# First full version: a four-layer GNN with residual layer norms, using one-hot matmul segment sums, a fallback for wide edge groups, and hand-placed semaphores on all five engines

A Trainium2 kernel in raw Bass, reviewed for correctness before it was run.

## The reference

~~~python
import numpy as np
import jax
import jax.numpy as jnp
def _softmax(x, axis=-1):
    return jax.nn.softmax(x, axis=axis)
def _gelu(x):
    return jax.nn.gelu(x, approximate=True)
def _silu(x):
    return jax.nn.silu(x)
def _sigmoid(x):
    return jax.nn.sigmoid(x)
def _layernorm(x, axis=-1, eps=1e-05):
    m = jnp.mean(x, axis=axis, keepdims=True)
    v = jnp.var(x, axis=axis, keepdims=True)
    return (x - m) / jnp.sqrt(v + eps)
def _scatter_add(tgt, idx, src, axis=0):
    return tgt.at[idx].add(src)
def _segment_sum(src, seg, n):
    return jax.ops.segment_sum(src, seg, n)
kernel_name = 'mk_gnn_resnorm_d4_gnn_r8_74e9ff'
def setup_inputs(seed: int=0):
    np.random.seed(seed)
    _w = jnp.asarray
    def _rec_inputs():
        import jax
        import jax.numpy as jnp
        _gk = jax.random.key(seed)
        x = -0.000202 + 1 * jax.random.normal(jax.random.fold_in(_gk, 1), (12500, 64), jnp.float32)
        _s = jax.random.randint(jax.random.fold_in(_gk, 2), (200000,), 0, 12500, jnp.int32)
        _d = jax.random.randint(jax.random.fold_in(_gk, 3), (200000,), 0, 12500, jnp.int32)
        _loop = jnp.arange(12500, dtype=jnp.int32)
        src = jnp.concatenate([_s, _d, _loop])
        dst = jnp.concatenate([_d, _s, _loop])
        _o = jnp.argsort(dst, stable=True)
        src = src[_o]
        dst = dst[_o]
        edge_weight = jax.random.uniform(jax.random.fold_in(_gk, 13), (412500,), jnp.float32, 0.0, 0.999999)
        return (x, src, dst, edge_weight)
    x, src, dst, edge_weight = _rec_inputs()
    def _L0_gnn_setup():
        import jax, jax.numpy as jnp
        import numpy as np
        V = 12500
        E = 200000
        C_IN = 64
        C_OUT = 64
        key = jax.random.key(seed)
        k1, k2, k3, k4, k5 = jax.random.split(key, 5)
        features = jax.random.normal(k1, (V, C_IN), dtype=jnp.float32)
        src = jax.random.randint(k2, (E,), 0, V, dtype=jnp.int32)
        tgt = jnp.sort(jax.random.randint(k3, (E,), 0, V, dtype=jnp.int32))
        W = jax.random.normal(k4, (C_OUT, 2 * C_IN), dtype=jnp.float32) * (1.0 / np.sqrt(2 * C_IN))
        b = jax.random.normal(k5, (C_OUT,), dtype=jnp.float32) * 0.01
        return {'features': features, 'src': src, 'tgt': tgt, 'W': W, 'b': b}
    _L0_gnn_all = _L0_gnn_setup()
    _L0_gnn_in = {k: v for k, v in _L0_gnn_all.items() if k in ('W', 'b')}
    del _L0_gnn_all
    def _L1_gnn_setup():
        import jax, jax.numpy as jnp
        import numpy as np
        N_NODES = 12500
        N_EDGES = 200000
        C_IN = 64
        C_OUT = 64
        FILL = 2.0
        key = jax.random.key(seed)
        k1, k2, k3, k4 = jax.random.split(key, 4)
        x = jax.random.normal(k1, (N_NODES, C_IN), dtype=jnp.float32)
        edge_index = jax.random.randint(k2, (2, N_EDGES), 0, N_NODES, dtype=jnp.int64)
        edge_weight = jax.random.uniform(k3, (N_EDGES,), dtype=jnp.float32)
        W = jax.random.normal(k4, (C_IN, C_OUT), dtype=jnp.float32) / np.sqrt(C_IN)
        b = jnp.zeros((C_OUT,), dtype=jnp.float32)
        return {'x': x, 'edge_index': edge_index, 'edge_weight': edge_weight, 'W': W, 'b': b}
    _L1_gnn_all = _L1_gnn_setup()
    _L1_gnn_in = {k: v for k, v in _L1_gnn_all.items() if k in ('W', 'b')}
    del _L1_gnn_all
    def _L2_gnn_setup():
        import jax, jax.numpy as jnp
        import numpy as np
        N_NODES = 6250
        N_EDGES = 100000
        D_IN = 64
        D_OUT = 64
        key = jax.random.key(seed)
        k1, k2, k3, k4 = jax.random.split(key, 4)
        feat = jax.random.normal(k1, (N_NODES, D_IN), dtype=jnp.float32)
        limit = float(np.sqrt(6.0 / (D_IN + D_OUT)))
        weight = jax.random.uniform(k2, (D_IN, D_OUT), dtype=jnp.float32, minval=-limit, maxval=limit)
        bias = jnp.zeros((D_OUT,), dtype=jnp.float32)
        src = jax.random.randint(k3, (N_EDGES,), 0, N_NODES, dtype=jnp.int32)
        dst = jax.random.randint(k4, (N_EDGES,), 0, N_NODES, dtype=jnp.int32)
        return {'feat': feat, 'weight': weight, 'bias': bias, 'src': src, 'dst': dst}
    _L2_gnn_all = _L2_gnn_setup()
    _L2_gnn_in = {k: v for k, v in _L2_gnn_all.items() if k in ('weight', 'bias')}
    del _L2_gnn_all
    def _L3_gnn_setup():
        import jax, jax.numpy as jnp
        import numpy as np
        N_NODES = 12500
        N_EDGES = 125000
        DIM = 64
        key = jax.random.key(seed)
        k1, k2, k3, k4, k5, k6 = jax.random.split(key, 6)
        ego_embed = jax.random.normal(k1, (N_NODES, DIM), dtype=jnp.float32)
        edge_val = jax.random.uniform(k2, (N_EDGES,), dtype=jnp.float32)
        edge_src = jax.random.randint(k3, (N_EDGES,), 0, N_NODES, dtype=jnp.int32)
        edge_dst = jax.random.randint(k4, (N_EDGES,), 0, N_NODES, dtype=jnp.int32)
        lim = float(np.sqrt(6.0 / (DIM + DIM)))
        W_gc = jax.random.uniform(k5, (DIM, DIM), minval=-lim, maxval=lim, dtype=jnp.float32)
        W_bi = jax.random.uniform(k6, (DIM, DIM), minval=-lim, maxval=lim, dtype=jnp.float32)
        b_gc = jnp.zeros((DIM,), dtype=jnp.float32)
        b_bi = jnp.zeros((DIM,), dtype=jnp.float32)
        return {'ego_embed': ego_embed, 'edge_val': edge_val, 'W_gc': W_gc, 'b_gc': b_gc, 'W_bi': W_bi, 'b_bi': b_bi, 'edge_src': edge_src, 'edge_dst': edge_dst}
    _L3_gnn_all = _L3_gnn_setup()
    _L3_gnn_in = {k: v for k, v in _L3_gnn_all.items() if k in ('W_gc', 'b_gc', 'W_bi', 'b_bi')}
    del _L3_gnn_all
    return {'x': x, 'src': src, 'dst': dst, 'edge_weight': edge_weight, 'L0_gnn_W': _L0_gnn_in['W'], 'L0_gnn_b': _L0_gnn_in['b'], 'L1_gnn_W': _L1_gnn_in['W'], 'L1_gnn_b': _L1_gnn_in['b'], 'L2_gnn_weight': _L2_gnn_in['weight'], 'L2_gnn_bias': _L2_gnn_in['bias'], 'L3_gnn_W_gc': _L3_gnn_in['W_gc'], 'L3_gnn_b_gc': _L3_gnn_in['b_gc'], 'L3_gnn_W_bi': _L3_gnn_in['W_bi'], 'L3_gnn_b_bi': _L3_gnn_in['b_bi']}
def reference(x, src, dst, edge_weight, L0_gnn_W, L0_gnn_b, L1_gnn_W, L1_gnn_b, L2_gnn_weight, L2_gnn_bias, L3_gnn_W_gc, L3_gnn_b_gc, L3_gnn_W_bi, L3_gnn_b_bi):
    import jax
    import jax.numpy as jnp
    def _L0_gnn_ref(features, src, tgt, W, b):
        import jax, jax.numpy as jnp
        import numpy as np
        V = 12500
        E = 200000
        C_IN = 64
        C_OUT = 64
        num_v = features.shape[0]
        local = features[tgt]
        nbr = features[src]
        x = jnp.concatenate([local, nbr - local], axis=-1)
        y = jnp.einsum('ec,oc->eo', x, W) + b
        s = jax.ops.segment_sum(y, tgt, num_segments=num_v)
        cnt = jax.ops.segment_sum(jnp.ones((y.shape[0],), y.dtype), tgt, num_segments=num_v)
        cnt = cnt[:, None]
        return jnp.where(cnt > 0, s / jnp.maximum(cnt, 1.0), 0.0)
    def _L1_gnn_ref(x, edge_index, edge_weight, W, b):
        import jax, jax.numpy as jnp
        import numpy as np
        N_NODES = 12500
        N_EDGES = 200000
        C_IN = 64
        C_OUT = 64
        FILL = 2.0
        N = x.shape[0]
        src, dst = (edge_index[0], edge_index[1])
        loop = jnp.arange(N)
        src_f = jnp.concatenate([src, loop])
        dst_f = jnp.concatenate([dst, loop])
        w_f = jnp.concatenate([edge_weight, jnp.full((N,), FILL, dtype=x.dtype)])
        deg = jax.ops.segment_sum(w_f, dst_f, num_segments=N)
        dinv = jnp.where(deg > 0, jax.lax.rsqrt(deg), jnp.zeros_like(deg))
        norm = dinv[src_f] * w_f * dinv[dst_f]
        xw = x @ W
        msg = xw[src_f] * norm[:, None]
        out = jax.ops.segment_sum(msg, dst_f, num_segments=N) + b
        return jnp.tanh(out)
    def _L2_gnn_ref(feat, weight, bias, src, dst):
        import jax, jax.numpy as jnp
        import numpy as np
        N_NODES = 6250
        N_EDGES = 100000
        D_IN = 64
        D_OUT = 64
        n = feat.shape[0]
        deg = jax.ops.segment_sum(jnp.ones_like(dst, dtype=feat.dtype), dst, num_segments=n)
        norm = jnp.clip(deg, 1.0) ** (-0.5)
        h = feat * norm[:, None]
        agg = jax.ops.segment_sum(h[src], dst, num_segments=n)
        rst = agg @ weight
        rst = rst * norm[:, None] + bias
        return rst
    def _L3_gnn_ref(ego_embed, edge_val, W_gc, b_gc, W_bi, b_bi, edge_src, edge_dst):
        import jax, jax.numpy as jnp
        import numpy as np
        N_NODES = 12500
        N_EDGES = 125000
        DIM = 64
        n = ego_embed.shape[0]
        msgs = edge_val[:, None] * ego_embed[edge_src]
        neighbor_embed = jax.ops.segment_sum(msgs, edge_dst, num_segments=n)
        add_embed = jax.nn.leaky_relu((ego_embed + neighbor_embed) @ W_gc.T + b_gc)
        wise_embed = jax.nn.leaky_relu(ego_embed * neighbor_embed @ W_bi.T + b_bi)
        return add_embed + wise_embed
    edge_index = jnp.stack([src, dst])
    x = _layernorm(x + _L0_gnn_ref(x, src, dst, L0_gnn_W, L0_gnn_b), axis=-1)
    x = _layernorm(x + _L1_gnn_ref(x, edge_index, edge_weight, L1_gnn_W, L1_gnn_b), axis=-1)
    x = _layernorm(x + _L2_gnn_ref(x, L2_gnn_weight, L2_gnn_bias, src, dst), axis=-1)
    x = _layernorm(x + _L3_gnn_ref(x, edge_weight, L3_gnn_W_gc, L3_gnn_b_gc, L3_gnn_W_bi, L3_gnn_b_bi, src, dst), axis=-1)
    return x
_drawn_inputs = setup_inputs
def setup_inputs(seed=0):
    import zlib
    import numpy as np
    out = dict(_drawn_inputs(seed))
    spreads = {'L1_gnn_b': (0.0, 0.1),
     'L2_gnn_bias': (0.0, 0.1),
     'L3_gnn_b_gc': (0.0, 0.443),
     'L3_gnn_b_bi': (0.0, 0.45)}
    factors = {}
    for name, (base, spread) in spreads.items():
        noise = np.random.default_rng([zlib.crc32(name.encode()), seed]).standard_normal(out[name].shape)
        drawn = base * np.exp(spread * noise) if base else spread * noise
        out[name] = jnp.asarray(drawn.astype(out[name].dtype))
    for name, factor in factors.items():
        out[name] = (out[name] * factor).astype(out[name].dtype)
    return out
~~~

## The kernel

A first version; none has passed the check yet.

The kernel runs four graph layers over destination-sorted edges. Each pass gathers source rows in groups of 2048 edges, builds a one-hot match of each edge against a 128-node window, and lets TensorE sum rows by node into PSUM, which VectorE adds into a node-indexed SBUF accumulator. A second phase handles nodes in 14 batches of 896: stage, transpose, multiply by the weights, add the residual, layer-normalise, and store the table the next pass gathers from. Loads and buffers alternate over two slots, and a runtime flag selects a slower path for groups whose nodes do not fit one window.

~~~python
import concourse.bass as bass
from concourse import mybir
from contextlib import ExitStack
F32 = mybir.dt.float32
I32 = mybir.dt.int32
U32 = mybir.dt.uint32
ALU = mybir.AluOpType
ACT = mybir.ActivationFunctionType
AX = mybir.AxisListType
P = 128
CHUNKS = 16
EDGE, GCN, NORM, BI = range(4)
WEIGHTED = (False, True, False, True)
EPS = 1e-5
SLOPE = 0.01
FILL = 2.0
def held(engine, value):
    return value if isinstance(value, int) else engine.to_reg(value)
class Chain:
    def __init__(self, engine, sem):
        self.engine, self.sem, self.base, self.k, self.turn, self.each = engine, sem, 0, 0, 0, 0
    def value(self):
        return self.base + self.turn * self.each + self.k if self.each else self.base + self.k
    def step(self, instruction):
        self.k += 1
        instruction.then_inc(self.sem, 1)
        self.engine.wait_ge(self.sem, self.value())
    def enter(self, turn, each):
        self.base, self.k, self.turn, self.each = self.base + self.k, 0, turn, each
    def leave(self, turns):
        assert self.k == self.each, (self.k, self.each)
        self.base, self.k, self.each = self.base + turns * self.each, 0, 0
def build(nc, x, src, dst, edge_weight, w0, b0, w1, b1, w2, b2, w_gc, b_gc, w_bi, b_bi, out):
    V, D = x.shape
    E = src.shape[0]
    GROUP = P * CHUNKS
    FULL = E // GROUP
    REST = E - FULL * GROUP
    TAIL_C = max(c for c in range(1, CHUNKS + 1) if REST % c == 0 and REST // c <= P)
    TAIL_P = REST // TAIL_C
    assert REST and TAIL_P <= P and FULL % 2 == 1
    NG = FULL + 1
    PAIRS = (FULL - 1) // 2
    TILES = -(-V // P)
    TB = 7
    NB = TILES // TB
    assert TILES == NB * TB and NB % 2 == 0
    VP = TILES * P
    BATCH = TB * P
    SR = D + 2
    tables = [x] + [nc.dram_tensor(f"table_{n}", (VP, D), F32, kind="Internal").ap() for n in (GCN, NORM, BI)]
    biases = (b0, b1, b2, b_gc, b_bi)
    with ExitStack() as ctx:
        def sb(name, shape, dt=F32):
            return ctx.enter_context(nc.sbuf_tensor(name, shape, dt))
        def ps(name, shape):
            return ctx.enter_context(nc.psum_tensor(name, shape, F32))
        def sem(name):
            return ctx.enter_context(nc.semaphore(name))
        src_ix = [sb(f"src_ix{s}", [P, CHUNKS], U32) for s in (0, 1)]
        dst_ix = [sb(f"dst_ix{s}", [P, CHUNKS], I32) for s in (0, 1)]
        weight = [sb(f"weight{s}", [P, CHUNKS]) for s in (0, 1)]
        first = [sb(f"first{s}", [P, 1], I32) for s in (0, 1)]
        offset = [sb(f"offset{s}", [P, CHUNKS]) for s in (0, 1)]
        match = [sb(f"match{s}", [P, CHUNKS, P]) for s in (0, 1)]
        rows = [sb(f"rows{s}", [P, CHUNKS, SR]) for s in (0, 1)]
        part = [ps(f"part{s}", [SR, P]) for s in (0, 1)]
        sums = sb("sums", [SR, VP + P])
        nodes = sb("nodes", [P, TILES, D])
        gcn_scale = sb("gcn_scale", [P, TILES])
        gcn_loop = sb("gcn_loop", [P, TILES])
        norm_scale = sb("norm_scale", [P, TILES])
        sums_b = [sb(f"sums_b{s}", [SR, BATCH]) for s in (0, 1)]
        nodes_b = [sb(f"nodes_b{s}", [P, TB, D]) for s in (0, 1)]
        feats_b = [sb(f"feats_b{s}", [D, BATCH]) for s in (0, 1)]
        prod_b = [sb(f"prod_b{s}", [D, BATCH]) for s in (0, 1)]
        result = [sb(f"result{s}", [P, TB, D]) for s in (0, 1)]
        work = sb("work", [P, TB, D])
        work2 = sb("work2", [P, TB, D])
        small = sb("small", [P, 8, 2 * TB])
        feats_ps = ps("feats_ps", [D, 1024])
        first_ps = ps("first_ps", [P, TB, SR])
        second_ps = ps("second_ps", [P, TB, D])
        ident = sb("ident", [P, P])
        iota_sb = sb("iota_sb", [P, P])
        iota = ps("iota", [P, P])
        ones = sb("ones", [P, 1])
        bias = sb("bias", [P, len(biases), D])
        w0_sb = sb("w0_sb", [D, 2, D])
        w0_own = sb("w0_own", [D, D])
        w0_sums = sb("w0_sums", [SR, SR])
        w1_sb = sb("w1_sb", [D, D])
        w2_sb = sb("w2_sb", [D, D])
        w_gc_sb = sb("w_gc_sb", [D, D])
        w_bi_sb = sb("w_bi_sb", [D, D])
        top = sb("top", [P, CHUNKS])
        low = sb("low", [P, CHUNKS])
        spread = sb("spread", [P, 4])
        flag = sb("flag", [1, 1], I32)
        outside = sb("outside", [P, CHUNKS, 2])
        s_loaded = [sem(f"s_loaded{s}") for s in (0, 1)]
        s_rows = [[sem(f"s_rows{n}_{s}") for s in (0, 1)] for n in range(4)]
        s_wcol = sem("s_wcol")
        s_offset = sem("s_offset")
        s_spread = sem("s_spread")
        s_equal = sem("s_equal")
        s_match = sem("s_match")
        s_part = sem("s_part")
        s_added = sem("s_added")
        s_cleared = sem("s_cleared")
        s_flag = sem("s_flag")
        s_out_ps = sem("s_out_ps")
        s_const = sem("s_const")
        s_nodes = sem("s_nodes")
        s_mem = sem("s_mem")
        s_ident = sem("s_ident")
        s_iota = sem("s_iota")
        s_prep = sem("s_prep")
        s_chain = sem("s_chain")
        s_staged = [sem(f"s_staged{n}") for n in range(4)]
        s_turned = [sem(f"s_turned{n}") for n in range(4)]
        s_feats = [sem(f"s_feats{n}") for n in range(4)]
        s_prods = [sem(f"s_prods{n}") for n in range(4)]
        s_taken = [sem(f"s_taken{n}") for n in range(4)]
        s_root_in = [sem(f"s_root_in{n}") for n in range(4)]
        s_root = [sem(f"s_root{n}") for n in range(4)]
        s_result = [sem(f"s_result{n}") for n in range(4)]
        s_stored = [[sem(f"s_stored{n}_{s}") for s in (0, 1)] for n in range(4)]
        r_loaded = [sem(f"r_loaded{n}") for n in range(4)]
        r_rows = [[sem(f"r_rows{n}_{j}") for j in (0, 1)] for n in range(4)]
        r_match = [sem(f"r_match{n}") for n in range(4)]
        r_part = [sem(f"r_part{n}") for n in range(4)]
        r_added = [sem(f"r_added{n}") for n in range(4)]
        block = ctx.enter_context(nc.Block())
        def shape_of(g):
            return (TAIL_P, TAIL_C) if isinstance(g, int) and g == FULL else (P, CHUNKS)
        def edges_of(array, g):
            p, c = shape_of(g)
            return array[bass.ds(g * GROUP, p * c)].rearrange("(p c) -> p c", c=c)
        def load_group(sp, g, s, loaded):
            p, c = shape_of(g)
            sp.dma_start(src_ix[s][0:p, 0:c].bitcast(I32), edges_of(src, g)).then_inc(loaded, 16)
            sp.dma_start(dst_ix[s][0:p, 0:c], edges_of(dst, g)).then_inc(loaded, 16)
            sp.dma_start(weight[s][0:p, 0:c], edges_of(edge_weight, g)).then_inc(loaded, 16)
            sp.dma_start(first[s][:, :], dst[bass.ds(g * GROUP, 1)].partition_broadcast(P)).then_inc(loaded, 16)
        LOADS = 4 * 16
        PER_SLOT = NG // 2
        ROOTS = (2, 2, 1, 1)
        SLOW = ((2, 5), (3, 4), (2, 4), (3, 4))
        @block.sync
        def _(sp):
            full_tiles = V // P
            with nc.allow_non_contiguous_dma(reason="weights are transposed and biases repeated once"):
                for n in range(4):
                    def load(g, s):
                        if not (isinstance(g, int) and n * NG + g < 2):
                            sp.wait_ge(s_added, n * NG - 1 + g)
                        load_group(sp, g, s, s_loaded[s])
                    load(0, 0)
                    load(1, 1)
                    if n == 0:
                        sp.dma_start(w0_sb[:, 0, :], w0[:, 0:D].rearrange("o c -> c o")).then_inc(s_const, 16)
                        sp.dma_start(w0_sb[:, 1, :], w0[:, D:2 * D].rearrange("o c -> c o")).then_inc(s_const, 16)
                        sp.dma_start(w1_sb[:, :], w1).then_inc(s_const, 16)
                        sp.dma_start(w2_sb[:, :], w2).then_inc(s_const, 16)
                        sp.dma_start(w_gc_sb[:, :], w_gc.rearrange("o c -> c o")).then_inc(s_const, 16)
                        sp.dma_start(w_bi_sb[:, :], w_bi.rearrange("o c -> c o")).then_inc(s_const, 16)
                        for k, b in enumerate(biases):
                            sp.dma_start(bias[:, k, :], b.partition_broadcast(P)).then_inc(s_const, 16)
                        sp.wait_ge(s_mem, 1)
                        sp.dma_start(nodes[:, 0:full_tiles, :],
                                     x[0:full_tiles * P, :].rearrange("(t p) f -> p t f", p=P)).then_inc(s_nodes, 16)
                        sp.dma_start(nodes[0:V - full_tiles * P, full_tiles, :],
                                     x[full_tiles * P:V, :]).then_inc(s_nodes, 16)
                    with sp.Fori(1, PAIRS) as i:
                        load(2 * i, 0)
                        load(2 * i + 1, 1)
                    load(FULL - 1, 0)
                    load(FULL, 1)
                    sp.wait_ge(s_flag, 1)
                    outside_any = sp.value_load(flag[0:1, 0:1], min_val=0, max_val=P)
                    with sp.If(outside_any > 0):
                        def reload(g, done):
                            sp.wait_ge(r_added[n], done)
                            load_group(sp, g, 0, r_loaded[n])
                        sp.wait_ge(s_added, (n + 1) * NG)
                        load_group(sp, 0, 0, r_loaded[n])
                        with sp.Fori(1, FULL) as g:
                            reload(g, g * TILES)
                        reload(FULL, FULL * TILES)
                    def store(b, s):
                        sp.wait_ge(s_result[n], b + 1)
                        sp.dma_start(tables[n + 1][bass.ds(b * BATCH, BATCH), :].rearrange("(t p) f -> p t f", p=P)
                                     if n < BI else
                                     out[bass.ds(b * BATCH, BATCH), :].rearrange("(t p) f -> p t f", p=P),
                                     result[s][:, :, :]).then_inc(s_stored[n][s], 16)
                    with sp.Fori(0, NB // 2 - 1) as i:
                        store(2 * i, 0)
                        store(2 * i + 1, 1)
                    store(NB - 2, 0)
                    if n < BI:
                        store(NB - 1, 1)
                    else:
                        at = (NB - 1) * BATCH
                        whole = (V - at) // P
                        sp.wait_ge(s_result[n], NB)
                        sp.dma_start(out[at:at + whole * P, :].rearrange("(t p) f -> p t f", p=P),
                                     result[1][:, 0:whole, :]).then_inc(s_stored[n][1], 16)
                        sp.dma_start(out[at + whole * P:V, :],
                                     result[1][0:V - at - whole * P, whole, :]).then_inc(s_stored[n][1], 16)
                sp.wait_ge(s_stored[BI][0], 16 * (NB // 2))
                sp.wait_ge(s_stored[BI][1], 16 * (NB // 2 + 1))
        @block.gpsimd
        def _(pool):
            nc.gpsimd.memset(ident[:, :], 0.0).then_inc(s_ident, 1)
            nc.gpsimd.iota(iota_sb[:, :], pattern=[[1, P]], base=0, channel_multiplier=0,
                           allow_small_or_imprecise_dtypes=True).then_inc(s_iota, 1)
            pool.wait_ge(s_ident, 1)
            nc.gpsimd.affine_select(out=ident[:, :], in_=ident[:, :], compare_op=ALU.not_equal, fill=1.0,
                                    base=0, pattern=[[-1, P]], channel_multiplier=1).then_inc(s_ident, 1)
            def gather(n, g, s, sems, single=False):
                p, c = shape_of(g)
                for j in range(c):
                    pool.indirect_dma_start(
                        rows[s][0:p, j, 0:D], None, tables[n][:, :],
                        bass.IndirectOffsetOnAxis(ap=src_ix[s][0:p, j:j + 1], axis=0),
                    ).then_inc(sems[j % len(sems)], 16)
            for n in range(4):
                def table_ready():
                    if n:
                        for s in (0, 1):
                            pool.wait_ge(s_stored[n - 1][s], 16 * (NB // 2))
                    else:
                        pool.wait_ge(s_ident, 2)
                def gather_group(g, s):
                    table_ready()
                    pool.wait_ge(s_loaded[s], LOADS * (n + 1) * PER_SLOT)
                    gather(n, g, s, [s_rows[n][s]])
                with pool.Fori(0, PAIRS) as i:
                    for s in (0, 1):
                        loads = held(pool, i * LOADS + LOADS * (n * PER_SLOT + 1))
                        table_ready()
                        pool.wait_ge(s_loaded[s], loads)
                        gather(n, None, s, [s_rows[n][s]])
                gather_group(FULL - 1, 0)
                gather_group(FULL, 1)
                pool.wait_ge(s_flag, 1)
                outside_any = pool.value_load(flag[0:1, 0:1], min_val=0, max_val=P)
                with pool.If(outside_any > 0):
                    with pool.Fori(0, FULL) as g:
                        loads = held(pool, g * LOADS + LOADS)
                        table_ready()
                        pool.wait_ge(r_loaded[n], loads)
                        gather(n, None, 0, r_rows[n])
                    pool.wait_ge(r_loaded[n], NG * LOADS)
                    gather(n, FULL, 0, r_rows[n])
        @block.scalar
        def _(act):
            act.wait_ge(s_iota, 1)
            nc.scalar.activation(iota[:, :], iota_sb[:, :], ACT.Copy).then_inc(s_iota, 1)
            act.wait_ge(s_mem, 3)
            def weight_column(g, s, uses):
                p, c = shape_of(g)
                act.wait_ge(s_loaded[s], uses)
                nc.scalar.activation(rows[s][0:p, 0:c, D + 1], weight[s][0:p, 0:c], ACT.Copy).then_inc(s_wcol, 1)
            with act.Fori(0, PAIRS) as i:
                weight_column(None, 0, i * LOADS + LOADS)
                weight_column(None, 1, i * LOADS + LOADS)
            weight_column(FULL - 1, 0, PER_SLOT * LOADS)
            weight_column(FULL, 1, PER_SLOT * LOADS)
            for n in range(4):
                act.wait_ge(s_added, (n + 1) * NG)
                act.wait_ge(s_flag, 1)
                outside_any = act.value_load(flag[0:1, 0:1], min_val=0, max_val=P)
                with act.If(outside_any > 0):
                    act.wait_ge(r_added[n], NG * TILES)
                height = SR if n == EDGE else D
                turned = n != NORM
                if n == EDGE:
                    act.wait_ge(s_nodes, 32)
                def stage(b, s):
                    nc.scalar.activation(sums_b[s][0:height, :], sums[0:height, bass.ds(b * BATCH, BATCH)],
                                         ACT.Copy).then_inc(s_staged[n], 1)
                    if turned:
                        nc.scalar.activation(nodes_b[s][:, :, :], nodes[:, bass.ds(b * TB, TB), :],
                                             ACT.Copy).then_inc(s_staged[n], 1)
                def roots(b, s):
                    if n in (EDGE, GCN):
                        act.wait_ge(s_turned[n], b + 1)
                        nc.scalar.activation(feats_b[s][:, :], feats_ps[:, 0:BATCH], ACT.Copy).then_inc(s_feats[n], 1)
                    if n == EDGE:
                        act.wait_ge(s_root_in[n], b * 2 + 1)
                        nc.scalar.activation(small[:, 3, :], small[:, 2, :], ACT.Sqrt).then_inc(s_root[n], 1)
                    if n == GCN:
                        act.wait_ge(s_root_in[n], b * 2 + 1)
                        nc.scalar.activation(work2[:, :, :], work[:, :, :], ACT.Tanh).then_inc(s_root[n], 1)
                    act.wait_ge(s_root_in[n], b * ROOTS[n] + ROOTS[n])
                    nc.scalar.activation(small[:, 7, 0:TB], small[:, 6, 0:TB], ACT.Sqrt).then_inc(s_root[n], 1)
                stage(0, 0)
                with act.Fori(0, NB // 2 - 1) as i:
                    stage(2 * i + 1, 1)
                    roots(2 * i, 0)
                    stage(2 * i + 2, 0)
                    roots(2 * i + 1, 1)
                stage(NB - 1, 1)
                roots(NB - 2, 0)
                roots(NB - 1, 1)
        @block.vector
        def _(dve):
            chain = Chain(dve, s_chain)
            nc.vector.memset(nodes[:, TILES - 1, :], 0.0).then_inc(s_mem, 1)
            for s in (0, 1):
                nc.vector.memset(rows[s][:, :, D:D + 1], 1.0).then_inc(s_mem, 1)
            nc.vector.memset(top[:, :], 0.0).then_inc(s_spread, 1)
            nc.vector.memset(low[:, :], 0.0).then_inc(s_spread, 1)
            nc.vector.memset(ones[:, :], 1.0).then_inc(s_prep, 1)
            dve.wait_ge(s_const, 11 * 16)
            dve.wait_ge(s_ident, 2)
            nc.vector.tensor_tensor(w0_own[:, :], w0_sb[:, 0, :], w0_sb[:, 1, :], ALU.subtract).then_inc(s_prep, 1)
            nc.vector.tensor_copy(w0_sums[:, :], ident[0:SR, 0:SR]).then_inc(s_prep, 1)
            dve.wait_ge(s_prep, 3)
            nc.vector.tensor_copy(w0_sums[0:D, 0:D], w0_sb[:, 1, :]).then_inc(s_prep, 1)
            dve.wait_ge(s_iota, 2)
            def turn_to_match(n, g, s, offsets, equal, matched, count):
                p, c = shape_of(g)
                nc.vector.tensor_tensor(match[s][0:p, 0:c, :],
                                        iota[0:p, :].unsqueeze(1).to_broadcast([p, c, P]),
                                        offsets[0:p, 0:c].unsqueeze(2).to_broadcast([p, c, P]),
                                        ALU.is_equal).then_inc(equal if WEIGHTED[n] else matched, 1)
                if WEIGHTED[n]:
                    dve.wait_ge(equal, count)
                    nc.vector.tensor_tensor(match[s][0:p, 0:c, :], match[s][0:p, 0:c, :],
                                            weight[s][0:p, 0:c].unsqueeze(2).to_broadcast([p, c, P]),
                                            ALU.mult).then_inc(matched, 1)
            for n in range(4):
                height = SR if n == EDGE else D
                if n:
                    dve.wait_ge(s_staged[n - 1], NB * (1 if n - 1 == NORM else 2))
                nc.vector.memset(sums[0:height, :], 0.0).then_inc(s_cleared, 1)
                weighted_before = sum(WEIGHTED[:n]) * NG
                def build_match(g, s, loads):
                    p, c = shape_of(g)
                    at = g + n * NG
                    dve.wait_ge(s_loaded[s], loads)
                    nc.vector.tensor_scalar(offset[s][0:p, 0:c], dst_ix[s][0:p, 0:c], first[s][0:p, 0:1], None,
                                            ALU.subtract).then_inc(s_offset, 1)
                    dve.wait_ge(s_offset, at + 1)
                    if n == EDGE:
                        dve.wait_ge(s_spread, 2 * g + 2)
                        nc.vector.tensor_tensor(top[0:p, 0:c], top[0:p, 0:c], offset[s][0:p, 0:c],
                                                ALU.max).then_inc(s_spread, 1)
                        nc.vector.tensor_tensor(low[0:p, 0:c], low[0:p, 0:c], offset[s][0:p, 0:c],
                                                ALU.min).then_inc(s_spread, 1)
                    turn_to_match(n, g, s, offset[s], s_equal, s_match, g + weighted_before + 1)
                def add_part(g, s):
                    at = g + n * NG
                    node = dve.value_load(first[s][0:1, 0:1], min_val=0, max_val=V - 1)
                    dve.wait_ge(s_part, at + 1)
                    dve.wait_ge(s_added, at) if not (isinstance(at, int) and at == 0) else None
                    nc.vector.tensor_tensor(sums[0:height, bass.ds(node, P)], sums[0:height, bass.ds(node, P)],
                                            part[s][0:height, :], ALU.add).then_inc(s_added, 1)
                before = n * PER_SLOT * LOADS
                build_match(0, 0, before + LOADS)
                dve.wait_ge(s_cleared, n + 1)
                with dve.Fori(0, PAIRS) as i:
                    build_match(2 * i + 1, 1, i * LOADS + before + LOADS)
                    add_part(2 * i, 0)
                    build_match(2 * i + 2, 0, i * LOADS + before + 2 * LOADS)
                    add_part(2 * i + 1, 1)
                build_match(FULL, 1, before + PER_SLOT * LOADS)
                add_part(FULL - 1, 0)
                add_part(FULL, 1)
                if n == EDGE:
                    dve.wait_ge(s_spread, 2 * NG + 2)
                    chain.step(nc.vector.tensor_reduce(spread[:, 0:1], top[:, :], AX.X, ALU.max))
                    chain.step(nc.vector.tensor_reduce(spread[:, 1:2], low[:, :], AX.X, ALU.min))
                    chain.step(nc.vector.tensor_scalar(spread[:, 2:3], spread[:, 0:1], float(P), None, ALU.is_ge))
                    chain.step(nc.vector.tensor_scalar(spread[:, 3:4], spread[:, 1:2], 0.0, None, ALU.is_lt))
                    nc.vector.tensor_tensor(spread[:, 2:3], spread[:, 2:3], spread[:, 3:4],
                                            ALU.max).then_inc(s_prep, 1)
                    dve.wait_ge(s_out_ps, 1)
                    nc.vector.tensor_copy(flag[0:1, 0:1], second_ps[0:1, 0, 0:1]).then_inc(s_flag, 1)
                dve.wait_ge(s_flag, 1)
                outside_any = dve.value_load(flag[0:1, 0:1], min_val=0, max_val=P)
                with dve.If(outside_any > 0):
                    def slow_group(g, done_groups):
                        p, c = shape_of(g)
                        per_window, head = SLOW[n]
                        base = done_groups * (head + TILES * per_window)
                        dve.wait_ge(r_loaded[n], done_groups * LOADS + LOADS)
                        steps = [
                            lambda: nc.vector.tensor_scalar(offset[0][0:p, 0:c], dst_ix[0][0:p, 0:c],
                                                            first[0][0:p, 0:1], None, ALU.subtract),
                            lambda: nc.vector.tensor_scalar(outside[0:p, 0:c, 0], offset[0][0:p, 0:c], 0.0, None,
                                                            ALU.is_ge),
                            lambda: nc.vector.scalar_tensor_tensor(outside[0:p, 0:c, 1], offset[0][0:p, 0:c],
                                                                   float(P), outside[0:p, 0:c, 0],
                                                                   ALU.is_lt, ALU.mult),
                            lambda: nc.vector.scalar_tensor_tensor(offset[1][0:p, 0:c], outside[0:p, 0:c, 1],
                                                                   float(2 * VP), dst_ix[0][0:p, 0:c],
                                                                   ALU.mult, ALU.add),
                        ]
                        if n == EDGE:
                            steps.append(lambda: nc.vector.tensor_copy(rows[0][0:p, 0:c, D + 1],
                                                                       weight[0][0:p, 0:c]))
                        for k, step in enumerate(steps):
                            step().then_inc(r_match[n], 1)
                            steps_done = held(dve, base + k + 1)
                            dve.wait_ge(s_flag, 1)
                            dve.wait_ge(r_match[n], steps_done)
                        with dve.Fori(0, TILES) as w:
                            now = w * per_window + base + head
                            nc.vector.tensor_tensor(match[0][0:p, 0:c, :],
                                                    iota[0:p, :].unsqueeze(1).to_broadcast([p, c, P]),
                                                    offset[1][0:p, 0:c].unsqueeze(2).to_broadcast([p, c, P]),
                                                    ALU.is_equal).then_inc(r_match[n], 1)
                            dve.wait_ge(r_match[n], now + 1)
                            if WEIGHTED[n]:
                                nc.vector.tensor_tensor(match[0][0:p, 0:c, :], match[0][0:p, 0:c, :],
                                                        weight[0][0:p, 0:c].unsqueeze(2).to_broadcast([p, c, P]),
                                                        ALU.mult).then_inc(r_match[n], 1)
                                dve.wait_ge(r_match[n], now + 2)
                            nc.vector.tensor_scalar(offset[1][0:p, 0:c], offset[1][0:p, 0:c], float(P), None,
                                                    ALU.subtract).then_inc(r_match[n], 1)
                            dve.wait_ge(r_part[n], w + done_groups * TILES + 1)
                            nc.vector.tensor_tensor(sums[0:height, bass.ds(w * P, P)],
                                                    sums[0:height, bass.ds(w * P, P)],
                                                    part[0][0:height, :], ALU.add).then_inc(r_added[n], 1)
                            dve.wait_ge(r_added[n], w + done_groups * TILES + 1)
                            dve.wait_ge(r_match[n], now + per_window)
                    with dve.Fori(0, FULL) as g:
                        slow_group(None, g)
                    slow_group(FULL, FULL)
                if n == EDGE:
                    dve.wait_ge(s_nodes, 32)
                def layer_norm(b, s):
                    own = nodes[:, bass.ds(b * TB, TB), :]
                    chain.step(nc.vector.tensor_reduce(small[:, 4, 0:TB], work[:, :, :], AX.X, ALU.add))
                    chain.step(nc.vector.tensor_scalar(small[:, 4, 0:TB], small[:, 4, 0:TB], 1.0 / D, None, ALU.mult))
                    chain.step(nc.vector.tensor_tensor(work[:, :, :], work[:, :, :],
                                                       small[:, 4, 0:TB].unsqueeze(2).to_broadcast([P, TB, D]),
                                                       ALU.subtract))
                    chain.step(nc.vector.tensor_tensor(work2[:, :, :], work[:, :, :], work[:, :, :], ALU.mult))
                    chain.step(nc.vector.tensor_reduce(small[:, 5, 0:TB], work2[:, :, :], AX.X, ALU.add))
                    chain.step(nc.vector.tensor_scalar(small[:, 5, 0:TB], small[:, 5, 0:TB], 1.0 / D, EPS,
                                                       ALU.mult, ALU.add))
                    nc.vector.reciprocal(small[:, 6, 0:TB], small[:, 5, 0:TB]).then_inc(s_root_in[n], 1)
                    dve.wait_ge(s_root[n], b * ROOTS[n] + ROOTS[n])
                    rstd = small[:, 7, 0:TB].unsqueeze(2).to_broadcast([P, TB, D])
                    if n == BI:
                        last = nc.vector.tensor_tensor(result[s][:, :, :], work[:, :, :], rstd, ALU.mult)
                    else:
                        chain.step(nc.vector.tensor_tensor(own, work[:, :, :], rstd, ALU.mult))
                        if n == NORM:
                            last = nc.vector.tensor_tensor(result[s][:, :, :], work[:, :, :], rstd, ALU.mult)
                        else:
                            scale = gcn_scale if n == EDGE else norm_scale
                            last = nc.vector.tensor_tensor(
                                result[s][:, :, :], own,
                                scale[:, bass.ds(b * TB, TB)].unsqueeze(2).to_broadcast([P, TB, D]), ALU.mult)
                    last.then_inc(s_result[n], 1)
                    dve.wait_ge(s_result[n], b + 1)
                def spread_bias(k):
                    return bias[:, k, :].unsqueeze(1).to_broadcast([P, TB, D])
                def batch(b, s, turn):
                    own = nodes[:, bass.ds(b * TB, TB), :]
                    if n == BI:
                        dve.wait_ge(s_turned[n], b + 1)
                        nc.vector.tensor_tensor(feats_b[s][:, :], feats_ps[:, 0:BATCH], sums_b[s][0:D, :],
                                                ALU.add).then_inc(s_feats[n], 1)
                        nc.vector.tensor_tensor(prod_b[s][:, :], feats_ps[:, 0:BATCH], sums_b[s][0:D, :],
                                                ALU.mult).then_inc(s_feats[n], 1)
                    dve.wait_ge(s_prods[n], b + 1)
                    if turn is not None:
                        dve.wait_ge(s_stored[n][s], turn * 16)
                    msg = first_ps[:, :, 0:D]
                    if n == EDGE:
                        count, degree = first_ps[:, :, D], first_ps[:, :, D + 1]
                        chain.step(nc.vector.tensor_scalar(small[:, 0, 0:TB], count, 1.0, None, ALU.max))
                        chain.step(nc.vector.tensor_scalar(small[:, 1, TB:2 * TB], degree, FILL, None, ALU.add))
                        chain.step(nc.vector.tensor_scalar(small[:, 0, TB:2 * TB], small[:, 1, TB:2 * TB], 1e-30, None,
                                                           ALU.max))
                        chain.step(nc.vector.tensor_scalar(small[:, 4, TB:2 * TB], small[:, 1, TB:2 * TB], 0.0, None,
                                                           ALU.is_gt))
                        nc.vector.reciprocal(small[:, 2, :], small[:, 0, :]).then_inc(s_root_in[n], 1)
                        chain.step(nc.vector.tensor_scalar(small[:, 4, 0:TB], count, 0.0, None, ALU.is_gt))
                        dve.wait_ge(s_root_in[n], b * 2 + 1)
                        chain.step(nc.vector.tensor_tensor(work[:, :, :], msg,
                                                           small[:, 2, 0:TB].unsqueeze(2).to_broadcast([P, TB, D]),
                                                           ALU.mult))
                        nc.vector.tensor_tensor(work2[:, :, :], work[:, :, :], second_ps[:, :, :],
                                                ALU.add).then_inc(s_taken[n], 1)
                        dve.wait_ge(s_taken[n], b + 1)
                        chain.step(nc.vector.tensor_tensor(work2[:, :, :], work2[:, :, :], spread_bias(0), ALU.add))
                        chain.step(nc.vector.tensor_tensor(work2[:, :, :], work2[:, :, :],
                                                           small[:, 4, 0:TB].unsqueeze(2).to_broadcast([P, TB, D]),
                                                           ALU.mult))
                        chain.step(nc.vector.tensor_tensor(work[:, :, :], work2[:, :, :], own, ALU.add))
                        dve.wait_ge(s_root[n], b * 2 + 1)
                        chain.step(nc.vector.reciprocal(small[:, 5, :], small[:, 3, :]))
                        chain.step(nc.vector.tensor_tensor(small[:, 5, :], small[:, 5, :], small[:, 2, :], ALU.mult))
                        chain.step(nc.vector.tensor_tensor(small[:, 5, :], small[:, 5, :], small[:, 3, :], ALU.add))
                        chain.step(nc.vector.tensor_scalar(small[:, 5, :], small[:, 5, :], 0.5, None, ALU.mult))
                        chain.step(nc.vector.tensor_copy(norm_scale[:, bass.ds(b * TB, TB)], small[:, 5, 0:TB]))
                        chain.step(nc.vector.tensor_tensor(gcn_scale[:, bass.ds(b * TB, TB)], small[:, 5, TB:2 * TB],
                                                           small[:, 4, TB:2 * TB], ALU.mult))
                        chain.step(nc.vector.tensor_scalar(small[:, 5, 0:TB], gcn_scale[:, bass.ds(b * TB, TB)],
                                                           FILL, None, ALU.mult))
                        chain.step(nc.vector.tensor_tensor(gcn_loop[:, bass.ds(b * TB, TB)],
                                                           gcn_scale[:, bass.ds(b * TB, TB)], small[:, 5, 0:TB],
                                                           ALU.mult))
                    if n == GCN:
                        chain.step(nc.vector.tensor_tensor(
                            work[:, :, :], msg,
                            gcn_scale[:, bass.ds(b * TB, TB)].unsqueeze(2).to_broadcast([P, TB, D]), ALU.mult))
                        nc.vector.tensor_tensor(
                            work2[:, :, :], second_ps[:, :, :],
                            gcn_loop[:, bass.ds(b * TB, TB)].unsqueeze(2).to_broadcast([P, TB, D]),
                            ALU.mult).then_inc(s_taken[n], 1)
                        dve.wait_ge(s_taken[n], b + 1)
                        chain.step(nc.vector.tensor_tensor(work[:, :, :], work[:, :, :], work2[:, :, :], ALU.add))
                        nc.vector.tensor_tensor(work[:, :, :], work[:, :, :], spread_bias(1),
                                                ALU.add).then_inc(s_root_in[n], 1)
                        dve.wait_ge(s_root[n], b * 2 + 1)
                        chain.step(nc.vector.tensor_tensor(work[:, :, :], work2[:, :, :], own, ALU.add))
                    if n == NORM:
                        nc.vector.tensor_tensor(
                            work[:, :, :], msg,
                            norm_scale[:, bass.ds(b * TB, TB)].unsqueeze(2).to_broadcast([P, TB, D]),
                            ALU.mult).then_inc(s_taken[n], 1)
                        dve.wait_ge(s_taken[n], b + 1)
                        chain.step(nc.vector.tensor_tensor(work[:, :, :], work[:, :, :], spread_bias(2), ALU.add))
                        chain.step(nc.vector.tensor_tensor(work[:, :, :], work[:, :, :], own, ALU.add))
                    if n == BI:
                        chain.step(nc.vector.tensor_tensor(work[:, :, :], msg, spread_bias(3), ALU.add))
                        nc.vector.tensor_tensor(work2[:, :, :], second_ps[:, :, :], spread_bias(4),
                                                ALU.add).then_inc(s_taken[n], 1)
                        chain.step(nc.vector.scalar_tensor_tensor(work[:, :, :], work[:, :, :], SLOPE, work[:, :, :],
                                                                  ALU.mult, ALU.max))
                        dve.wait_ge(s_taken[n], b + 1)
                        chain.step(nc.vector.scalar_tensor_tensor(work2[:, :, :], work2[:, :, :], SLOPE,
                                                                  work2[:, :, :], ALU.mult, ALU.max))
                        chain.step(nc.vector.tensor_tensor(work[:, :, :], work[:, :, :], work2[:, :, :], ALU.add))
                        chain.step(nc.vector.tensor_tensor(work[:, :, :], work[:, :, :], own, ALU.add))
                    layer_norm(b, s)
                each = {EDGE: 17 + 7, GCN: 3 + 7, NORM: 2 + 7, BI: 5 + 6}[n]
                chain.enter(0, 0)
                batch(0, 0, None)
                batch(1, 1, None)
                assert chain.k == 2 * each, (n, chain.k, each)
                with dve.Fori(1, NB // 2) as i:
                    chain.enter(i - 1, 2 * each)
                    batch(2 * i, 0, i)
                    batch(2 * i + 1, 1, i)
                chain.leave(NB // 2 - 1)
        @block.tensor
        def _(pe):
            def sum_by_node(n, g, s, done):
                p, c = shape_of(g)
                height = SR if n == EDGE else D
                for j in range(c):
                    last = nc.tensor.matmul(part[s][0:height, :], rows[s][0:p, j, 0:height], match[s][0:p, j, :],
                                            start=(j == 0), stop=(j == c - 1))
                last.then_inc(done, 1)
            for n in range(4):
                def sum_group(g, s, rows_in):
                    at = g + n * NG
                    pe.wait_ge(s_rows[n][s], rows_in)
                    pe.wait_ge(s_match, at + 1)
                    if n == EDGE:
                        pe.wait_ge(s_wcol, at + 1)
                    sum_by_node(n, g, s, s_part)
                ROWS = CHUNKS * 16
                with pe.Fori(0, PAIRS) as i:
                    sum_group(2 * i, 0, i * ROWS + ROWS)
                    sum_group(2 * i + 1, 1, i * ROWS + ROWS)
                sum_group(FULL - 1, 0, PER_SLOT * ROWS)
                sum_group(FULL, 1, (PER_SLOT - 1) * ROWS + TAIL_C * 16)
                if n == EDGE:
                    pe.wait_ge(s_prep, 5)
                    nc.tensor.matmul(second_ps[0:1, 0, 0:1], spread[:, 2:3], ones[:, 0:1], start=True,
                                     stop=True).then_inc(s_out_ps, 1)
                pe.wait_ge(s_flag, 1)
                outside_any = pe.value_load(flag[0:1, 0:1], min_val=0, max_val=P)
                with pe.If(outside_any > 0):
                    per_window, head = SLOW[n]
                    def slow_group(g, done_groups, rows_in):
                        rows_held = [held(pe, v) for v in rows_in]
                        pe.wait_ge(s_flag, 1)
                        for j in (0, 1):
                            pe.wait_ge(r_rows[n][j], rows_held[j])
                        with pe.Fori(0, TILES) as w:
                            pe.wait_ge(r_match[n], w * per_window + done_groups * (head + TILES * per_window)
                                       + head + per_window)
                            sum_by_node(n, g, 0, r_part[n])
                    half = CHUNKS // 2 * 16
                    with pe.Fori(0, FULL) as g:
                        slow_group(None, g, [g * half + half] * 2)
                    slow_group(FULL, FULL, [FULL * half + (TAIL_C + 1) // 2 * 16, FULL * half + TAIL_C // 2 * 16])
                height = SR if n == EDGE else D
                per_stage = 1 if n == NORM else 2
                pe.wait_ge(s_prep, 5)
                def turn_nodes(b, s, waits):
                    staged, read = held(pe, b * 2 + 2), held(pe, b * (2 if n == BI else 1))
                    pe.wait_ge(s_ident, 2)
                    pe.wait_ge(s_staged[n], staged)
                    if waits:
                        pe.wait_ge(s_feats[n], read)
                    for t in range(TB):
                        last = nc.tensor.transpose(feats_ps[:, t * P:(t + 1) * P], nodes_b[s][:, t, :], ident[:, :])
                    last.then_inc(s_turned[n], 1)
                def products(b, s, waits):
                    if n == NORM:
                        pe.wait_ge(s_staged[n], b + 1)
                    else:
                        pe.wait_ge(s_feats[n], b * (2 if n == BI else 1) + (2 if n == BI else 1))
                    if waits:
                        pe.wait_ge(s_taken[n], b)
                    first_w = (w0_sums[:, :], w1_sb[:, :], w2_sb[:, :], w_gc_sb[:, :])[n]
                    second_w = (w0_own[:, :], w1_sb[:, :], None, w_bi_sb[:, :])[n]
                    first_in = feats_b[s] if n == BI else sums_b[s]
                    second_in = prod_b[s] if n == BI else feats_b[s]
                    for t in range(TB):
                        last = nc.tensor.matmul(first_ps[:, t, 0:height], first_in[0:height, t * P:(t + 1) * P],
                                                first_w, start=True, stop=True)
                        if second_w is not None:
                            last = nc.tensor.matmul(second_ps[:, t, :], second_in[:, t * P:(t + 1) * P],
                                                    second_w, start=True, stop=True)
                    last.then_inc(s_prods[n], 1)
                def batch(b, s, waits):
                    if n != NORM:
                        turn_nodes(b, s, waits)
                    products(b, s, waits)
                batch(0, 0, False)
                batch(1, 1, True)
                with pe.Fori(1, NB // 2) as i:
                    batch(2 * i, 0, True)
                    batch(2 * i + 1, 1, True)
_INS = ['x', 'src', 'dst', 'edge_weight', 'L0_gnn_W', 'L0_gnn_b', 'L1_gnn_W', 'L1_gnn_b', 'L2_gnn_weight',
        'L2_gnn_bias', 'L3_gnn_W_gc', 'L3_gnn_b_gc', 'L3_gnn_W_bi', 'L3_gnn_b_bi']
def kernel(**inputs):
    import numpy as _np
    import concourse.bacc as _bacc
    from concourse import mybir as _mybir
    from concourse.bass_utils import run_bass_kernel_spmd as _run
    nc = _bacc.Bacc("TRN2", target_bir_lowering=False, num_devices=1)
    arrays, args = {}, []
    for name in _INS:
        a = _np.ascontiguousarray(inputs[name])
        arrays[f"in_{name}_dram"] = a
        args.append(nc.dram_tensor(f"in_{name}_dram", a.shape, _mybir.dt.from_np(a.dtype), kind="ExternalInput").ap())
    out = nc.dram_tensor("out_0_dram", arrays["in_x_dram"].shape, _mybir.dt.float32, kind="ExternalOutput").ap()
    build(nc, *args, out)
    r = _run(nc, [arrays], core_ids=[0])
    return r.results[0]["out_0_dram"]
~~~

## The check

The check is the build for the chip, then a run in the instruction-level simulator with its race detector on. The run must end, and the outputs must be finite and agree with the reference within bounds. The ways it can end:

A. it passes
B. a data race: two accesses to the same memory (SBUF, PSUM or DRAM) that nothing orders, a PSUM bank conflict among them
C. a semaphore race: a wait that different increments can meet, or an increment or clear that is not ordered with a wait and can change what the wait sees
D. deadlock or hang: instructions wait on each other for ever, whether the build finds the cycle, the simulator stops, or the run times out
E. NaN or inf turns up in an output or on the way
F. wrong values: finite, but they differ from the reference by more than the check allows
G. a read of memory that was never written or still holds another tile's data, or an access out of bounds
H. the build refuses the kernel: no space, an operand or instruction that the hardware rules do not allow, or a check of the builder such as low-precision accumulation
I. the chip stops the program with an error

## The review, before the run

Sizes: E=412500 gives FULL=201, REST=852, TAIL_C=12, TAIL_P=71, NG=202, PAIRS=100. V=12500 gives TILES=98, NB=14, VP=12544. SBUF use is near 140 KB per partition. PSUM needs seven banks if each tensor starts on its own bank.

**Slot reuse.** Everything rests on `sp.wait_ge(s_added, n * NG - 1 + g)`. Group g loads only after add g-2 has finished. That add waited for `s_part`, and PE waited for `s_rows`, `s_match` and, in pass 0, `s_wcol`. So the indices, weight, `first`, `offset`, `match`, `rows` and `part` of the slot are all idle. Across passes, group 0 waits for n*202-1 and group 1 for n*202. Safe.

**Load and gather counts.** A slot gets 64 per group and 101 groups per pass; the waits `LOADS * (n * PER_SLOT + 1)` and `before + PER_SLOT * LOADS` agree. Gathers add 256 per group; the tail wait is 100*256+192. Only one group per slot semaphore is in flight, and waits take full totals. Safe.

**VectorE same-engine order.** `offset` is waited on through `s_offset`, and `top`/`low` through `2 * g + 2`. The equality goes through `s_equal`, and successive adds through `s_added`. Chain steps are 24, 10, 9 and 11 per batch, matching `each`. In the loop, `base + (i-1)*2*each + k` continues from the two peeled batches, and `leave(6)` closes it. Safe.

**Accumulator.** The `sums` memset waits for all of `s_staged[n-1]` (28, or 14 after NORM), and the first add waits for `s_cleared`. The largest dynamic slice ends at 12499+128=12627, below 12672. Safe.

**Batch phase.**
- ACT restages `sums_b[0]` for batch 2i+2 only after `roots(2i)`. That waited for the layer norm, which followed `s_prods`.
- `feats_ps` is rewritten only after `s_feats >= b` (2b in BI). `first_ps` and `second_ps` wait for `s_taken >= b`, which is incremented after the last reads of `msg`, `count` and `degree`.
- `result[s]` waits for `turn * 16`. Between passes, the gather's wait for 112 on both `s_stored` semaphores orders its reuse.
- `small` rows 2, 3, 6 and 7 pass between DVE and ACT through `s_root_in`/`s_root`, with ROOTS 2,2,1,1. Safe.

**Deadlock.** ACT stages b+1 before `roots(b)`, so PE can transpose ahead. SP finishes its loads before it waits for the flag. DVE's early memsets precede its constant waits. The final store wait of 8*16 on slot 1 counts six loop stores plus two pieces. No cycle found.

**Uninitialised data.** The padded tail of `nodes` is zeroed before the x DMA. Tail matmuls use 71 partitions. The count column is memset and the weight column is written by ACT. Padding rows stay finite because the reciprocal inputs are clamped or have EPS added.

**PSUM.** The Trainium skill page "PSUM — Partial Sum Buffer" forbids two engines in one bank and quadrant at once. `part0` and `part1` are 512 B each, and DVE reads one while PE writes the other, so this needs a bank per tensor. `first_ps` takes 1848 B and fits one bank. No instruction has two PSUM tensor inputs.

**Numerics.** `w0_own` and `w0_sums` reproduce W·[local, nbr-local] and carry count and degree. The GCN loop term is 2·dinv². NORM uses the unweighted count, and BI uses transposed weights and slope 0.01. Data and accumulation are fp32; node ids are exact. The int32 pointer scalar `first` is allowed by the page "DVE: scalar operands, raw-bit mode, write accounting and state across instructions".

**Fallback.** About 33 edges per node puts 2048 edges over roughly 62 nodes, so the flag should be 0. The branch must still build. It deserves the least trust: `r_match` would reach 202*298=60196, with immediates near 59900 in `slow_group(FULL, FULL)`, while `r_rows` is split to stay near 25800. A builder limit on wait values, or on registers from the many expressions, would show here. No shown rule sets such a limit.

Chances: A 0.59, B 0.10, C 0.05, D 0.06, E 0.01, F 0.05, G 0.03, H 0.10, I 0.01.

Forecast: A

## The result

The version passed the check.

## Why

No earlier try or run with a part left out is shown. The pass says that the whole holds; the reasons below come from reading the code.

**Two slots, 202 groups a pass.** SP reloads a slot only after `sp.wait_ge(s_added, n * NG - 1 + g)`, which means that the add of group g-2 is complete. That add stood behind `s_part`. PE raised `s_part` only after `s_rows`, `s_match` and, in pass 0, `s_wcol`. One number therefore frees the indices, weights, `match`, `rows` and `part`. A wait one lower would let SP overwrite a slot whose last add was still open.

**Overlapping windows.** A group advances about 62 nodes but adds a 128-column window, so neighbouring adds touch the same columns of `sums`. `dve.wait_ge(s_added, at)` orders each read-modify-write behind the one before. Up to `add_part(FULL - 1, 0)` the load wait carries the same order: `build_match` of group g+1 comes before the add of group g and waits for a load that SP issued after the add of group g-1. For the last add, `add_part(FULL, 1)`, this wait stands alone; without it, issue order on one engine would be all that separates the last two adds.

**Counts.** A slot receives 64 load increments a group and 101 groups a pass. The gathers give 256 a group, and 192 in the tail. Each wait asks for the full total with one group of that slot in flight, so a part of one DMA's count cannot stand in for another's. The `Chain` bases rest on `each` being 24, 10, 9 and 11. The assertion on `2 * each` and the one in `leave` would stop the build on a miscount.

**Batch phase PSUM.** `pe.wait_ge(s_taken[n], b)` matters most in NORM. There `products` otherwise waits only for `s_staged`, and ACT stages one batch ahead, so PE could rewrite `first_ps` while VectorE still read the previous batch. In the other passes `s_feats` already carries that order.

**Flag path.** The flag matmul writes `second_ps[0:1, 0, 0:1]`, VectorE copies it to `flag`, and PE passes `pe.wait_ge(s_flag, 1)` before any product reuses that tensor. `s_prep` reaches 5 only with the last write of `spread`.

**Between passes.** The `sums` memset waits for `NB` or `2 * NB` stage increments, so ACT has finished reading. After pass 0, each gather waits for 112 on both `s_stored` semaphores of the pass before, so the table is complete. That same wait also covers the first reuse of `result`, where `turn` is None.

**Values.** `w0_sums` is the neighbour weight with a 2×2 identity for count and degree, and `w0_own` is the difference of the two halves. Division is guarded by the clamps at 1.0 and 1e-30 and by EPS, so the 44 padding rows stay finite.

**Not settled.** The build accepted the fallback, including `r_match` waits near 60000. Its execution is not run as far as anything shown tells: at about 62 nodes a group the flag should be 0. The placement of PSUM tensors is not printed either; the pass is consistent with each tensor starting on its own bank. The error margin is not printed.

## On a chip

The layer-norm `ACT.Sqrt` takes the root of a plain reciprocal with no refinement step, while the EDGE scales do get one; a skill page says the chip's sqrt table is not fp32-exact. `part0` and `part1` have to sit in different banks here, which the skill makes a condition for PE to write one while VectorE reads the other. The fallback's behaviour on a chip rests on nothing shown.

## The review in hindsight

The forecast was right. The step that decided it was tying every slot buffer to the single wait on `s_added` and then following that add back through `s_part` to `s_rows`, `s_match` and `s_wcol`. The matching of totals, 64 per group for the loads and 256 for the gathers with 192 in the tail, closed the semaphore doubts. The chain counts were also worked out rather than trusted.

There are two real gaps. The review writes "so this needs a bank per tensor" and leaves it there. The review does not close that point, so part of the 0.10 on B stayed open.

It also never traces the flag matmul, which borrows `second_ps` and is protected by `pe.wait_ge(s_flag, 1)`. Its line on `s_taken` is right, but does not note that PE's wait carries the order alone in NORM, while `s_feats` carries it too in the other passes.

The doubt about large `r_match` waits was fair, and the build settled it. The review correctly kept apart that the branch must build and that it should not execute.

## What to carry to other kernels

In a hand-synchronised pipeline, find for each slot the last consumer and check, through the semaphores that each step waited on, that its completion implies all the others; a buffer for which it does not needs a wait of its own. When several DMAs in flight together share a semaphore, wait only for their full total, since the Trainium skill page "DMA: Bandwidth & Descriptors" says that a later DMA's early increments can fill an earlier one's count. Where one body serves several passes, look for the pass with the fewest other waits, because there a guard that is redundant elsewhere may carry the order alone. A branch that was built is not a branch that was run.
